# A change to a kernel

A Trainium2 kernel in Tile for eight cores. Each change is traced through the code before it is run; then its result is given, and at the end why.

## The inputs

From the reference program:

~~~python
kernel_name = 'mk_decoder_preln_d1_seqx_r8_f1b4e3'
~~~

The reference program's inputs, by name, type and shape, before any split over the cores:

~~~text
x: bfloat16 [32, 128, 128]
ctx_1024: bfloat16 [32, 128, 128]
L0_attn_Wq: bfloat16 [128, 128]
L0_attn_bq: bfloat16 [128]
L0_attn_Wk: bfloat16 [128, 128]
L0_attn_bk: bfloat16 [128]
L0_attn_Wv: bfloat16 [128, 128]
L0_attn_bv: bfloat16 [128]
L0_attn_Wo: bfloat16 [128, 128]
L0_attn_bo: bfloat16 [128]
L0_xattn_Wq: bfloat16 [128, 128]
L0_xattn_bq: bfloat16 [128]
L0_xattn_Wk: bfloat16 [128, 128]
L0_xattn_bk: bfloat16 [128]
L0_xattn_Wv: bfloat16 [128, 128]
L0_xattn_bv: bfloat16 [128]
L0_ffn_centroids: bfloat16 [8, 128]
L0_ffn_w1: bfloat16 [8, 128, 512]
L0_ffn_b1: bfloat16 [8, 512]
L0_ffn_w2: bfloat16 [8, 512, 128]
L0_ffn_b2: bfloat16 [8, 128]
L0_ffn_gamma: bfloat16 [8, 128]
L0_ffn_beta: bfloat16 [8, 128]
~~~

## The kernel

This version passes the check below. Parts that the changes do not touch are left out, as marked.

~~~python
from concourse import bass, mybir
F32 = mybir.dt.float32
F16 = mybir.dt.float16
BF = mybir.dt.bfloat16
AF = mybir.ActivationFunctionType
ALU = mybir.AluOpType
AX = mybir.AxisListType
EPS = 1e-5
B = 4
E = 8
CAP = 128
def input_shard_spec():
    s = (("core_a", "core_b", "hbm"), None, None)
    return {"x": s, "ctx_1024": s}
def run_interleaved(gens):
    t = 0
    live = list(gens)
    while live:
        nxt = []
        for s, g in live:
            if s <= t:
                try:
                    next(g)
                except StopIteration:
                    continue
            nxt.append((s, g))
        live = nxt
        t += 1
def kernel(tc, ins, outs):
    nc = tc.nc
    out = outs[0]
    with (
        tc.sbuf_pool(name="const", bufs=1) as cp,
        tc.sbuf_pool(name="work", bufs=4) as wp,
        tc.psum_pool(name="ps", bufs=1) as pp,
    ):
        def big():
# ... lines 38 to 55 stand in the diff
            t = cp.tile(shape, dt, name=name)
            eng.dma_start(out=t[:], in_=src)
            return t
        nc.scalar.preload_act_table_set("natural_log_exp_and_others")
        x = ld(nc.sync, "x", ins["x"].rearrange("b s d -> s b d"), [128, B, 128])
        wq = ld(nc.sync, "wq", ins["L0_attn_Wq"][:, :], [128, 128])
        wk = ld(nc.sync, "wk", ins["L0_attn_Wk"][:, :], [128, 128])
        bq = ld(nc.scalar, "bq", col("L0_attn_bq"), [128, 1])
        wo = ld(nc.sync, "wo", ins["L0_attn_Wo"][:, :], [128, 128])
        wv = ld(nc.sync, "wv", ins["L0_attn_Wv"][:, :], [128, 128])
        bv = ld(nc.scalar, "bv", col("L0_attn_bv"), [128, 1])
        bob = ld(nc.scalar, "bob", row("L0_attn_bo").broadcast_to([128, 128]), [128, 128])
        ctx = ld(nc.sync, "ctx", ins["ctx_1024"].rearrange("b s d -> s b d"), [128, B, 128])
        xwk = ld(nc.sync, "xwk", ins["L0_xattn_Wk"][:, :], [128, 128])
        xwv = ld(nc.sync, "xwv", ins["L0_xattn_Wv"][:, :], [128, 128])
        xwq = ld(nc.sync, "xwq", ins["L0_xattn_Wq"][:, :], [128, 128])
        w1 = ld(nc.sync, "w1", ins["L0_ffn_w1"].rearrange("e d f -> d e f"), [128, E, 512])
        w2 = ld(nc.sync, "w2", ins["L0_ffn_w2"].rearrange("e (p c) d -> p e c d", c=4), [128, E, 4, 128])
        ident = cp.tile([128, 128], BF, name="ident")
        nc.vector.memset(ident[:], 0.0)
        nc.gpsimd.affine_select(out=ident[:], in_=ident[:], compare_op=ALU.not_equal, fill=1.0, base=0,
                                pattern=[[-1, 128]], channel_multiplier=1)
        ones = cp.tile([128, 128], BF, name="ones")
# ... lines 79 to 85 stand in the diff
        nc.gpsimd.affine_select(out=hm4[:], in_=hm4[:], compare_op=ALU.is_ge, fill=0.0, base=0,
                                pattern=[[-8, 4], [-32, 4]], channel_multiplier=1)
        nc.gpsimd.affine_select(out=hm4[:], in_=hm4[:], compare_op=ALU.is_ge, fill=0.0, base=7,
                                pattern=[[8, 4], [32, 4]], channel_multiplier=-1)
        identf = cp.tile([128, 128], F32, name="identf")
        nc.vector.tensor_copy(identf[:], ident[:])
        lt = cp.tile([128, 128], BF, name="lt")
        nc.gpsimd.affine_select(out=lt[:], in_=ones[:], compare_op=ALU.is_gt, fill=0.0, base=0,
                                pattern=[[1, 128]], channel_multiplier=-1)
        xbk = ld(nc.gpsimd, "xbk", col("L0_xattn_bk"), [128, 1])
        xbq = ld(nc.gpsimd, "xbq", col("L0_xattn_bq"), [128, 1])
        xbvb = ld(nc.gpsimd, "xbvb", row("L0_xattn_bv").broadcast_to([128, 128]), [128, 128])
# ... lines 98 to 106 left out
        iota = cp.tile([128, E * CAP], F16, name="iota")
        nc.gpsimd.iota(iota[:], pattern=[[1, E * CAP]], base=1, channel_multiplier=0,
                       allow_small_or_imprecise_dtypes=True)
        iotap = cp.tile([128, E], F32, name="iotap")
        nc.gpsimd.iota(iotap[:], pattern=[[CAP, E]], base=1, channel_multiplier=1,
# ... lines 112 to 115 left out
        nc.gpsimd.iota(crz[0:1, 1, :], pattern=[[CAP, E]], base=0, channel_multiplier=0,
                       allow_small_or_imprecise_dtypes=True)
        va = cp.tile([128, B, 16, 9], BF, name="va")
        nc.vector.memset(va[:], 1.0)
        sel = cp.tile([128, E, 128], BF, name="sel")
        nc.vector.tensor_scalar(out=sel[:], in0=ident[:, 0:8].unsqueeze(2).broadcast_to([128, E, 128]),
                                scalar1=1.0 / 128, scalar2=None, op0=ALU.mult)
        hm1 = cp.tile([128, 4], F32, name="hm1")
        nc.vector.tensor_reduce(out=hm1[:], in_=hm4[:], axis=AX.X, op=ALU.add)
        A = cp.tile([128, 128], BF, name="A")
        ac = cp.tile([128, 1], F32, name="ac")
        Bv = cp.tile([128, 128], BF, name="Bv")
        cvo = cp.tile([128, 128], F32, name="cvo")
# ... lines 129 to 162 stand in the diff
        yT = cp.tile([128, B, 128], BF, name="yT")
        vo = cp.tile([128, B, 128], BF, name="vo")
        x1 = cp.tile([128, B, 128], F32, name="x1")
        SC = 1.0 / (128.0 ** 0.5)
        SX = 1.0 / (8.0 ** 0.5)
# ... lines 168 to 226 stand in the diff
        w3 = cp.tile([128, 3, 128], BF, name="w3")
        KT = cp.tile([128, B, 128], BF, name="KT")
        ctxT = cp.tile([128, B, 128], BF, name="ctxT")
        def prep_ctx():
            p = big()[:, 0:256].bitcast(BF).rearrange("p (k d) -> p k d", k=4)
            for k, t in enumerate((xwk, xwv, xwq)):
                nc.tensor.transpose(p[:, k, :], t[:], ident[:])
            nc.scalar.copy(w3[:], p[:, 0:3, :])
            nc.gpsimd.tensor_copy(xbf[:, 0:1], xbk[:])
            nc.gpsimd.tensor_copy(xbf[:, 1:2], xbq[:])
            yield
            p = big()[:, 0:256].bitcast(BF).rearrange("p (k d) -> p k d", k=4)
            for b in range(B):
                nc.tensor.transpose(p[:, b, :], ctx[:, b, :], ident[:])
            nc.scalar.copy(ctxT[:], p[:])
            yield
            p = big()
            nc.tensor.matmul(p[:], w3[:, 0, :], ctxT[:], start=True, stop=True)
            nc.scalar.activation(KT[:].rearrange("p b k -> p (b k)"), p[:], AF.Identity, bias=xbf[:, 0:1])
            p = big()[:].rearrange("p (b d) -> p b d", b=B)
            for b in range(B):
                nc.tensor.matmul(p[:, b, :], ctxT[:, b, :], w3[:, 1, :], start=True, stop=True)
            yield
            for c in range(4):
                nc.gpsimd.tensor_scalar(out=KTm[:, c, :, :], in0=KT[:], scalar1=hm1[:, c:c + 1], scalar2=0.0,
                                        op0=ALU.mult, op1=ALU.add)
            for b in range(B):
                nc.vector.tensor_tensor(out=va[:, b, :, 0:8], in0=p[:, b, :].rearrange("p (h i) -> p h i", i=8),
                                        in1=xbvb[:].rearrange("p (h i) -> p h i", i=8), op=ALU.add)
                yield
        w1p = cp.tile([128, E, 4, 128], BF, name="w1p")
        cpT = cp.tile([128, E], F32, name="cpT")
        def prep_ffn():
            cm = cp.tile([8, 2], F32, name="cm")
            cst = cp.tile([8, 6], F32, name="cst")
            nc.vector.bn_stats(out=cst[:], in_=cent[:])
            nc.vector.bn_aggr(out=cm[:], in_=cst[:])
# ... lines 264 to 270 stand in the diff
            nc.gpsimd.tensor_tensor(out=gb[:, 1, :], in0=bet[:], in1=gam[:], op=ALU.subtract)
            for k in range(2):
                nc.tensor.transpose(p[:, 8 + 8 * k:16 + 8 * k], gb[:, k, :], identf[:8, :8])
            nc.vector.tensor_copy(cpT[:], p[:, 0:8])
            gT = cp.tile([128, 2, 8], F32, name="gT")
            nc.vector.tensor_copy(gT[:, 0, :], p[:, 8:16])
            nc.vector.tensor_scalar(out=gT[:, 1, :], in0=p[:, 16:24], scalar1=1.0 / 128, scalar2=None, op0=ALU.mult)
            nc.gpsimd.tensor_scalar(out=b2z[:], in0=b2z[:], scalar1=128.0, scalar2=0.0, op0=ALU.mult, op1=ALU.add)
            yield
            for e in range(E):
                p = big()
                M = wp.tile([128, 128], BF, name="M")
                nc.gpsimd.tensor_scalar(out=M[:], in0=ident[:], scalar1=gT[:, 0, e:e + 1],
                                        scalar2=gT[:, 1, e:e + 1], op0=ALU.mult, op1=ALU.add)
                nc.tensor.matmul(p[:], M[:], w1[:, e, :], start=True, stop=False)
                nc.tensor.matmul(p[:], sel[:, e, :], b1z[:], start=False, stop=True)
                (nc.scalar.copy if e % 2 == 0 else nc.vector.tensor_copy)(
                    w1p[:, e, :, :].rearrange("p c f -> p f c"), p[:].rearrange("p (f c) -> p f c", c=4))
                yield
# ... lines 290 to 299 stand in the diff
        rzx = cp.tile([128, B, 16], F32, name="rzx")
        st = {}
        def exps(b, qb, ee):
            for j in range(4):
                p = big()
                for c in range(4):
                    nc.tensor.matmul(p[:, 128 * c:128 * c + 128], KTm[32 * j:32 * j + 32, c, b, :],
                                     qb[32 * j:32 * j + 32, :], start=True, stop=True, tile_position=(32 * j, 0))
                nc.scalar.activation(ee[:, 4 * j:4 * j + 4, :], p[:].rearrange("p (c q) -> p c q", q=128), AF.Exp,
                                     scale=SX)
        def exps_safe(b, qb, ee):
            for j in range(4):
                p = big()
                nc.tensor.matmul(p[:], qb[32 * j:32 * j + 32, :], KTm[32 * j:32 * j + 32, :, b, :], start=True,
                                 stop=True, tile_position=(32 * j, 0))
                nm = wp.tile([128, 4], F32, name="nm")
                nc.vector.tensor_reduce(out=nm[:], in_=p[:].rearrange("p (c k) -> p c k", k=128), axis=AX.X,
                                        op=ALU.max)
                nc.vector.tensor_scalar(out=nm[:], in0=nm[:], scalar1=-SX, scalar2=None, op0=ALU.mult)
                pn = wp.tile([128, 4, 128], BF, name="pn")
                for c in range(4):
                    nc.scalar.activation(pn[:, c, :], p[:, 128 * c:128 * c + 128], AF.Exp, bias=nm[:, c:c + 1],
                                         scale=SX)
                t = big()[:, 0:256].bitcast(BF).rearrange("p (c q) -> p c q", c=4)
# ... lines 324 to 405 stand in the diff
        Gov = cp.tile([128, B, NO * CAP], BF, name="Gov")
        pvb = cp.tile([128, B, 128], F16, name="pvb")
        ov = cp.tile([128, 4, 8], F32, name="ov")
        zer = cp.tile([128, 8], F32, name="zer")
        nc.vector.memset(zer[:], 0.0)
        eov = cp.tile([128, 4], F32, name="eov")
        eoi = cp.tile([128, 4], mybir.dt.int32, name="eoi")
        oho = cp.tile([128, B, 8], F32, name="oho")
        pvv = cp.tile([128, B, 8], F32, name="pvv")
        pov = cp.tile([128, B], F32, name="pov")
        GT = cp.tile([128, NB, B * 128], BF, name="GT")
        xsT = cp.tile([128, NB, CAP], BF, name="xsT")
        ys = cp.tile([128, NB, 128], BF, name="ys")
        mine = cp.tile([128, B, 128], BF, name="mine")
        def new_rk():
            rk = acc()[:, 0:16 * (B + 1)].rearrange("p (b t e) -> p b t e", t=2, e=8)
            nc.tensor.matmul(rk, ones[:], crz[:].unsqueeze(1).broadcast_to([128, B + 1, 2, 8]), start=True, stop=True,
                             skip_group_check=True)
            st["rk"] = rk
        def overflow():
            tot = st["rk"][:, B, 0, :]
            nc.vector.tensor_scalar(out=ov[:, 0, :], in0=tot, scalar1=128.5, scalar2=None, op0=ALU.is_gt)
            nc.vector.scalar_tensor_tensor(out=ov[:, 0, :], in0=tot, scalar=256.5, in1=ov[:, 0, :], op0=ALU.is_gt,
                                           op1=ALU.add)
            nc.vector.scalar_tensor_tensor(out=ov[:, 0, :], in0=tot, scalar=384.5, in1=ov[:, 0, :], op0=ALU.is_gt,
                                           op1=ALU.add)
            nc.vector.tensor_tensor_scan(out=ov[:, 1, :], data0=ov[:, 0, :], data1=zer[:], initial=0.0, op0=ALU.add,
                                         op1=ALU.add)
            nc.vector.scalar_tensor_tensor(out=ov[:, 2, :], in0=ov[:, 0, :], scalar=-1.0, in1=ov[:, 1, :],
                                           op0=ALU.mult, op1=ALU.add)
            yield
# ... lines 437 to 443 stand in the diff
                nc.vector.tensor_scalar(out=ov[:, 3, :], in0=ov[:, 1, :], scalar1=o + 0.5, scalar2=0.0, op0=ALU.is_lt,
                                        op1=ALU.add, accum_out=eov[:, o:o + 1])
            nc.vector.tensor_scalar(out=eoi[:, 0:NO], in0=eov[:, 0:NO], scalar1=float(E - 1), scalar2=None,
                                    op0=ALU.min)
            yield
            st["eregs"] = [nc.values_load(eoi[0:1, o:o + 1], engines=[mybir.EngineType.PE], min_val=0, max_val=E - 1,
                                          skip_runtime_bounds_check_because="clamped to E - 1 just above")
                           for o in range(NO)]
            nc.vector.tensor_reduce(out=pov[:], in_=pvv[:], axis=AX.X, op=ALU.add)
            yield
            p = big()
            for b in range(B):
                nc.vector.tensor_scalar(out=Gov[:, b, :], in0=iota[:, 0:NO * CAP], scalar1=pov[:, b:b + 1],
                                        scalar2=None, op0=ALU.is_equal)
                nc.tensor.transpose(p[:, 128 * b:128 * b + 128], pov[:, b:b + 1].broadcast_to([128, 128]), identf[:])
            nc.scalar.copy(pvb[:].rearrange("p b t -> p (b t)"), p[:])
            yield
            g = big()
            for b in range(B):
                nc.tensor.matmul(g[:, 0:NO * CAP], xh1[:, b, :], Gov[:, b, :], start=(b == 0), stop=(b == B - 1))
            nc.scalar.copy(xsT[:, E:NB, :], g[:, 0:NO * CAP].rearrange("p (e s) -> p e s", e=NO))
            yield
        def gather():
            for half in range(2):
                g = big()
                for b in range(B):
                    nc.tensor.matmul(g[:], xh1[:, b, :], G[:, b, 512 * half:512 * half + 512], start=(b == 0),
                                     stop=(b == B - 1))
                nc.scalar.copy(xsT[:, 4 * half:4 * half + 2, :].rearrange("p e s -> p (e s)"), g[:, 0:256])
                nc.vector.tensor_copy(xsT[:, 4 * half + 2:4 * half + 4, :].rearrange("p e s -> p (e s)"),
                                      g[:, 256:512])
                yield
        def expert(k):
# ... lines 477 to 479 left out
                SL = sel[:, k, :]
            else:
                r = st["eregs"][k - E]
                W1 = lambda c: w1p[:, bass.ds(r, 1), c, :]
                W2 = lambda c: w2[:, bass.ds(r, 1), c, :]
                SL = sel[:, bass.ds(r, 1), :]
            h = big()
            for c in range(4):
                nc.tensor.matmul(h[:, 128 * c:128 * c + 128], W1(c), xsT[:, k, :], start=True, stop=True)
# ... lines 489 to 495 stand in the diff
            pb = posbc if k < E else pvb
            nc.vector.tensor_scalar(out=GT[:, k, :], in0=pb[:].rearrange("p b t -> p (b t)"),
                                    scalar1=iotap[:, k % E:k % E + 1], scalar2=None, op0=ALU.is_equal)
            nc.vector.tensor_copy(ys[:, k, :], p[:, 0:128])
            yield
            y = st["y"]
            for b in range(B):
                nc.tensor.matmul(y[:, b, :], GT[:, k, 128 * b:128 * b + 128], ys[:, k, :],
                                 start=(k == 0 and b == 0), stop=(k == NB - 1), skip_group_check=True)
            yield
        def experts():
            st["y"] = acc()[:].rearrange("p (b d) -> p b d", b=B)
            run_interleaved([(k, expert(k)) for k in range(NB)])
            y = st["y"]
            for b in range(B):
                nc.vector.scalar_tensor_tensor(out=mine[:, b, :], in0=y[:, b, :], scalar=alpha[:, b:b + 1],
                                               in1=sf[:, b, :], op0=ALU.mult, op1=ALU.add)
        good = cp.tile([128, 2, B * 16], F32, name="good")
        goodb = cp.tile([128, B * 16], BF, name="goodb")
        flag = cp.tile([128, 1], F32, name="flag")
        flagi = cp.tile([128, 1], mybir.dt.int32, name="flagi")
        LO, HI = 1e-25, 1e25
        def guard():
            z = rzx[:].rearrange("p b h -> p (b h)")
# ... lines 520 to 550 stand in the diff
            cc.remote_dma_broadcast_einops(every[:], mine[:].rearrange("p b d -> p (b d)"), remote_sem=recv,
                                           repeat="R p f -> S p R f")
            cc.wait_inc(recv, 16, acquire=[every[:]])
        nc.sync.dma_start(out=out.rearrange("(r b) s d -> s r b d", r=8),
                          in_=every[:].rearrange("p r (b d) -> p r b d", b=B))
~~~

## The check

Each version is built for the chip and then run in the instruction-level simulator with its race detector on. The run must end, and the outputs must be finite and agree with the reference within bounds. A version can fail by a data race, a semaphore race, a deadlock, NaN or inf, wrong values, a read of memory that it has not written, or a refusal by the build. The simulator fills memory that was never written with NaN and refuses most reads of bytes that still belong to an earlier tile. Tile gives a tile its slot at its first write; tiles of one tag take their slots in the order in which the code first writes them, while other ready work may be reordered; a deadlock over slots is found when the kernel is built.

## Change 1, to the kernel above

~~~diff
--- before.py
+++ after.py
@@ -38,18 +38,11 @@
             return pp.tile([128, 512], F32, name="big", bufs=4)
         def acc():
             return pp.tile([128, 512], F32, name="acc", bufs=1)
-        bank = [pp.tile([128, 512], F32, name=f"bank{i}", bufs=1) for i in range(3)]
-        turn = {}
-        def ring(key, slots):
-            k = turn.get(key, 0)
-            turn[key] = k + 1
-            return slots[k % len(slots)]
-        sp = lambda: ring("sp", [bank[0][:, 128 * i:128 * i + 128] for i in range(4)])
-        sm = lambda: ring("sm", [bank[1][:, 128 * i:128 * i + 128] for i in range(4)])
-        smb = lambda: sm()[:, 0:64].bitcast(BF)
-        po = lambda: ring("po", [bank[2][:, 144 * i:144 * i + 144] for i in range(3)])
-        aff = lambda: ring("aff", [bank[2][:, 432 + 24 * i:456 + 24 * i] for i in range(3)])
-        l2 = lambda: ring("l2", bank)
+        def sm():
+            return pp.tile([128, 512], F32, name="sm", bufs=3)
+        def pair(p, dt=F32):
+            p = p[:, 0:256] if dt is F32 else p[:, 0:128].bitcast(dt)
+            return p.rearrange("p (k d) -> p k d", k=2)
         col = lambda n: ins[n].rearrange("(p o) -> p o", o=1)
         row = lambda n: ins[n].rearrange("(o p) -> o p", o=1)
         def ld(eng, name, src, shape, dt=BF):
@@ -79,7 +72,7 @@
         nc.vector.memset(ones[:], 1.0)
         eps = cp.tile([128, 1], F32, name="eps")
         nc.vector.memset(eps[:], EPS)
-        mhalf = cp.tile([128, 1], F32, name="mhalf")
+        mhalf = cp.tile([128, 2], F32, name="mhalf")
         nc.vector.memset(mhalf[:], -0.5)
         hm4 = cp.tile([128, 4, 4], BF, name="hm4")
         nc.vector.memset(hm4[:], 1.0)
@@ -129,34 +122,33 @@
         xb = cp.tile([128, B, 128], F32, name="xb")
         woT = cp.tile([128, 128], BF, name="woT")
         def prep_self():
-            p = po()
+            p = sm()
             nc.tensor.matmul(p[:, 0:128], wq[:], wk[:], start=True, stop=True)
             nc.tensor.matmul(p[:, 128:129], wk[:], bq[:], start=True, stop=True)
             nc.scalar.copy(A[:], p[:, 0:128])
-            nc.vector.tensor_copy(ac[:], p[:, 128:129])
-            yield
-            p = smb()
-            nc.tensor.transpose(p[:], wo[:], ident[:])
-            nc.scalar.copy(woT[:], p[:])
+            nc.scalar.copy(ac[:], p[:, 128:129])
+            yield
+            p = sm()[:, 0:64].bitcast(BF)
+            nc.tensor.transpose(p, wo[:], ident[:])
+            nc.scalar.copy(woT[:], p)
             yield
             p = sm()
-            nc.tensor.matmul(p[:], wv[:], woT[:], start=True, stop=True)
-            nc.scalar.copy(Bv[:], p[:])
-            yield
-            p = sm()
-            nc.tensor.matmul(p[:], bv[:].broadcast_to([128, 128]), woT[:], start=True, stop=True)
-            nc.vector.tensor_tensor(out=cvo[:], in0=p[:], in1=bob[:], op=ALU.add)
+            nc.tensor.matmul(p[:, 0:128], wv[:], woT[:], start=True, stop=True)
+            nc.tensor.matmul(p[:, 128:256], bv[:].broadcast_to([128, 128]), woT[:], start=True, stop=True)
+            nc.vector.tensor_copy(Bv[:], p[:, 0:128])
+            nc.vector.tensor_tensor(out=cvo[:], in0=p[:, 128:256], in1=bob[:], op=ALU.add)
             yield
             for b in range(B):
                 nc.gpsimd.tensor_tensor(out=xb[:, b, :], in0=x[:, b, :], in1=cvo[:], op=ALU.add)
                 yield
         def stats(src, tag):
-            st = wp.tile([128, 6], F32, name="bst" + tag)
-            nc.vector.bn_stats(out=st[:], in_=src)
-            mv = wp.tile([128, 2], F32, name="bmv" + tag)
-            nc.vector.bn_aggr(out=mv[:], in_=st[:])
-            r = wp.tile([128, 1], F32, name="rs" + tag)
-            nc.scalar.activation(r[:], mv[:, 1:2], AF.Ln, bias=eps[:])
+            mv = wp.tile([128, 2, 2], F32, name="bmv" + tag)
+            for i in range(2):
+                st = wp.tile([128, 6], F32, name="bst" + tag)
+                nc.vector.bn_stats(out=st[:], in_=src[:, i, :])
+                nc.vector.bn_aggr(out=mv[:, i, :], in_=st[:])
+            r = wp.tile([128, 2], F32, name="rs" + tag)
+            nc.scalar.activation(r[:], mv[:, :, 1], AF.Ln, bias=eps[:])
             nc.scalar.activation(r[:], r[:], AF.Exp, scale=-0.5)
             return mv, r
         xnT = cp.tile([128, B, 128], BF, name="xnT")
@@ -168,59 +160,74 @@
         def layernorm_T(src, tag):
             mv, r = stats(src, tag)
             yield
-            xn = wp.tile([128, 128], BF, name="xn" + tag)
-            nc.vector.tensor_scalar(out=xn[:], in0=src, scalar1=mv[:, 0:1], scalar2=r[:], op0=ALU.subtract,
-                                    op1=ALU.mult)
-            yield
-            p = smb()
-            nc.tensor.transpose(p[:], xn[:], ident[:])
+            xn = wp.tile([128, 2, 128], BF, name="xn" + tag)
+            for i in range(2):
+                nc.vector.tensor_scalar(out=xn[:, i, :], in0=src[:, i, :], scalar1=mv[:, i, 0:1],
+                                        scalar2=r[:, i:i + 1], op0=ALU.subtract, op1=ALU.mult)
+            yield
+            p = pair(sm(), BF)
+            for i in range(2):
+                nc.tensor.transpose(p[:, i, :], xn[:, i, :], ident[:])
             return p
-        def self_attn(b):
-            p = yield from layernorm_T(x[:, b, :], "a")
-            nc.scalar.copy(xnT[:, b, :], p[:])
-            yield
-            p = sm()
-            nc.tensor.matmul(p[:], A[:], xnT[:, b, :], start=True, stop=True)
-            nc.scalar.activation(yT[:, b, :], p[:], AF.Identity, bias=ac[:])
-            yield
-            s = sp()
-            nc.tensor.matmul(s[:], yT[:, b, :], xnT[:, b, :], start=True, stop=True)
-            p = sm()
-            nc.tensor.matmul(p[:], xnT[:, b, :], Bv[:], start=True, stop=True)
-            yield
-            m8 = wp.tile([128, 4, 8], F32, name="m8")
-            sw = wp.tile([128, 128], F32, name="sw")
-            nc.vector.max(out=m8[:, 0, :], in_=s[:])
-            nmx = wp.tile([128, 1], F32, name="nmx")
-            nc.gpsimd.tensor_scalar(out=nmx[:], in0=m8[:, 0, 0:1], scalar1=-SC, scalar2=None, op0=ALU.mult)
-            nc.scalar.copy(vo[:, b, :], p[:])
-            yield
+        def self_attn(g):
+            bs = slice(2 * g, 2 * g + 2)
+            p = yield from layernorm_T(x[:, bs, :], "a")
+            nc.scalar.copy(xnT[:, bs, :], p)
+            yield
+            p = pair(sm())
+            nc.tensor.matmul(p, A[:], xnT[:, bs, :], start=True, stop=True)
+            nc.scalar.activation(yT[:, bs, :], p, AF.Identity, bias=ac[:])
+            yield
+            p = pair(sm())
+            for i in range(2):
+                nc.tensor.matmul(p[:, i, :], yT[:, 2 * g + i, :], xnT[:, 2 * g + i, :], start=True, stop=True)
+            s = wp.tile([128, 2, 128], F32, name="s")
+            nc.scalar.copy(s[:], p)
+            yield
+            p = pair(sm())
+            for i in range(2):
+                nc.tensor.matmul(p[:, i, :], xnT[:, 2 * g + i, :], Bv[:], start=True, stop=True)
+            m8 = wp.tile([128, 2, 4, 8], F32, name="m8")
+            sw = wp.tile([128, 2, 128], F32, name="sw")
+            nmx = wp.tile([128, 2], F32, name="nmx")
+            for i in range(2):
+                nc.vector.max(out=m8[:, i, 0, :], in_=s[:, i, :])
+            nc.gpsimd.tensor_scalar(out=nmx[:], in0=m8[:, :, 0, 0], scalar1=-SC, scalar2=None, op0=ALU.mult)
+            nc.scalar.copy(vo[:, bs, :], p)
+            yield
+            ex = wp.tile([128, 2, 128], F32, name="ex")
             src = s
-            ex = wp.tile([128, 128], F32, name="ex")
             for k in range(3):
-                nc.vector.match_replace(out=sw[:], in_to_replace=m8[:, k, :], in_values=src[:], imm_value=-3.0e38)
-                if k == 0:
-                    nc.scalar.activation(ex[:], s[:], AF.Exp, bias=nmx[:], scale=SC)
-                yield
-                nc.vector.max(out=m8[:, k + 1, :], in_=sw[:])
+                for i in range(2):
+                    nc.vector.match_replace(out=sw[:, i, :], in_to_replace=m8[:, i, k, :], in_values=src[:, i, :],
+                                            imm_value=-3.0e38)
+                    if k == 0:
+                        nc.scalar.activation(ex[:, i, :], s[:, i, :], AF.Exp, bias=nmx[:, i:i + 1], scale=SC)
+                yield
+                for i in range(2):
+                    nc.vector.max(out=m8[:, i, k + 1, :], in_=sw[:, i, :])
                 src = sw
                 yield
-            pt = wp.tile([128, 128], BF, name="pt")
-            z = wp.tile([128, 1], F32, name="z")
-            nc.vector.scalar_tensor_tensor(out=pt[:], in0=s[:], scalar=m8[:, 3, 7:8], in1=ex[:], op0=ALU.is_ge,
-                                           op1=ALU.mult, accum_out=z[:])
-            rz = wp.tile([128, 1], F32, name="rz")
-            yield
+            pt = wp.tile([128, 2, 128], BF, name="pt")
+            z = wp.tile([128, 2], F32, name="z")
+            for i in range(2):
+                nc.vector.scalar_tensor_tensor(out=pt[:, i, :], in0=s[:, i, :], scalar=m8[:, i, 3, 7:8],
+                                               in1=ex[:, i, :], op0=ALU.is_ge, op1=ALU.mult, accum_out=z[:, i:i + 1])
+            rz = wp.tile([128, 2], F32, name="rz")
             nc.vector.reciprocal(rz[:], z[:])
-            p = smb()
-            nc.tensor.transpose(p[:], pt[:], ident[:])
-            ptT = wp.tile([128, 128], BF, name="ptT")
-            nc.scalar.copy(ptT[:], p[:])
-            yield
-            o = sm()
-            nc.tensor.matmul(o[:], ptT[:], vo[:, b, :], start=True, stop=True)
-            nc.vector.scalar_tensor_tensor(out=x1[:, b, :], in0=o[:], scalar=rz[:], in1=xb[:, b, :], op0=ALU.mult,
-                                           op1=ALU.add)
+            yield
+            p = pair(sm(), BF)
+            for i in range(2):
+                nc.tensor.transpose(p[:, i, :], pt[:, i, :], ident[:])
+            ptT = wp.tile([128, 2, 128], BF, name="ptT")
+            nc.scalar.copy(ptT[:], p)
+            yield
+            p = pair(sm())
+            for i in range(2):
+                nc.tensor.matmul(p[:, i, :], ptT[:, i, :], vo[:, 2 * g + i, :], start=True, stop=True)
+            for i in range(2):
+                nc.vector.scalar_tensor_tensor(out=x1[:, 2 * g + i, :], in0=p[:, i, :], scalar=rz[:, i:i + 1],
+                                               in1=xb[:, 2 * g + i, :], op0=ALU.mult, op1=ALU.add)
             yield
         xbf = cp.tile([128, 2], F32, name="xbf")
         KTm = cp.tile([128, 4, B, 128], BF, name="KTm")
@@ -264,7 +271,7 @@
             cc = cp.tile([8, 128], F32, name="cc")
             nc.vector.tensor_scalar(out=cc[:], in0=cent[:], scalar1=cm[:, 0:1], scalar2=None, op0=ALU.subtract)
             yield
-            p = aff()
+            p = sm()
             nc.tensor.transpose(p[:, 0:8], cc[:], identf[:8, :8])
             gb = cp.tile([8, 2, 128], F32, name="gb")
             nc.gpsimd.tensor_copy(gb[:, 0, :], gam[:])
@@ -290,10 +297,10 @@
         x2 = cp.tile([128, B, 128], F32, name="x2")
         sf = cp.tile([128, B, 128], F32, name="sf")
         alpha = cp.tile([128, B], F32, name="alpha")
-        amax = cp.tile([128, B, 8], F32, name="amax")
+        amax = cp.tile([128, B], F32, name="amax")
         oneh = cp.tile([128, B, 2, 8], BF, name="oneh")
         ohm = cp.tile([128, B, 8], BF, name="ohm")
-        rank = cp.tile([128, B, 8], F32, name="rank")
+        rank = cp.tile([128, B, 2, 8], F32, name="rank")
         xh1 = cp.tile([128, B, 128], BF, name="xh1")
         G = cp.tile([128, B, E * CAP], BF, name="G")
         posbc = cp.tile([128, B, 128], F16, name="posbc")
@@ -324,82 +331,96 @@
                 for c in range(4):
                     nc.tensor.transpose(t[:, c, :], pn[:, c, :], ident[:])
                 nc.scalar.copy(ee[:, 4 * j:4 * j + 4, :], t)
-        def xattn(b, safe=False):
-            p = yield from layernorm_T(x1[:, b, :], "b")
-            xT = wp.tile([128, 128], BF, name="xT")
-            nc.scalar.copy(xT[:], p[:])
-            yield
-            p = sm()
-            nc.tensor.matmul(p[:], w3[:, 2, :], xT[:], start=True, stop=True)
-            qb = wp.tile([128, 128], BF, name="qb")
-            nc.scalar.activation(qb[:], p[:], AF.Identity, bias=xbf[:, 1:2])
-            yield
-            ee = wp.tile([128, 16, 128], BF, name="ee")
-            (exps_safe if safe else exps)(b, qb, ee)
-            yield
-            o = po()[:, 0:144].rearrange("p (h i) -> p h i", i=9)
-            for h in range(16):
-                nc.tensor.matmul(o[:, h, :], ee[:, h, :], va[:, b, h, :], start=True, stop=True)
-            nc.vector.reciprocal(rzx[:, b, :], o[:, :, 8])
-            yield
-            ox = wp.tile([128, 16, 8], F32, name="ox")
-            nc.vector.tensor_tensor(out=ox[:], in0=o[:, :, 0:8],
-                                    in1=rzx[:, b, :].unsqueeze(2).broadcast_to([128, 16, 8]), op=ALU.mult)
-            yield
-            nc.vector.tensor_tensor(out=x2[:, b, :], in0=ox[:].rearrange("p h i -> p (h i)"), in1=x1[:, b, :],
-                                    op=ALU.add)
-            yield
-            p = sm()
-            nc.tensor.transpose(p[:], x2[:, b, :], identf[:])
-            x2T = wp.tile([128, 128], F32, name="x2T")
-            nc.scalar.copy(x2T[:], p[:])
-            mv, r1 = stats(x2[:, b, :], "c")
-            yield
-            t3 = wp.tile([128, 6], F32, name="t3")
-            nc.gpsimd.tensor_scalar(out=t3[:, 0:1], in0=mv[:, 1:2], scalar1=1.0 + EPS, scalar2=EPS * EPS, op0=ALU.mult,
-                                    op1=ALU.add)
-            nc.gpsimd.tensor_tensor(out=t3[:, 0:1], in0=t3[:, 0:1], in1=mhalf[:], op=ALU.pow)
-            nc.gpsimd.tensor_scalar(out=t3[:, 1:2], in0=mv[:, 0:1], scalar1=-1.0, scalar2=None, op0=ALU.mult)
-            nc.gpsimd.tensor_scalar(out=t3[:, 2:3], in0=t3[:, 1:2], scalar1=t3[:, 0:1], scalar2=1.0, op0=ALU.mult,
-                                    op1=ALU.add)
-            nc.gpsimd.tensor_scalar(out=xh1[:, b, :], in0=x2[:, b, :], scalar1=t3[:, 0:1], scalar2=t3[:, 2:3],
-                                    op0=ALU.mult, op1=ALU.add)
-            p = aff()
-            nc.tensor.matmul(p[:, 0:8], x2T[:], cpT[:], start=True, stop=True)
-            nc.vector.max(out=amax[:, b, :], in_=p[:, 0:8])
-            yield
-            nc.vector.tensor_scalar(out=oneh[:, b, :, :], in0=p[:, 0:8].unsqueeze(1).broadcast_to([128, 2, 8]),
-                                    scalar1=amax[:, b, 0:1], scalar2=None, op0=ALU.is_ge)
+        def xattn(g, safe=False):
+            bs = slice(2 * g, 2 * g + 2)
+            p = yield from layernorm_T(x1[:, bs, :], "b")
+            xT = wp.tile([128, 2, 128], BF, name="xT")
+            nc.scalar.copy(xT[:], p)
+            yield
+            p = pair(sm())
+            nc.tensor.matmul(p, w3[:, 2, :], xT[:], start=True, stop=True)
+            qb = wp.tile([128, 2, 128], BF, name="qb")
+            nc.scalar.activation(qb[:], p, AF.Identity, bias=xbf[:, 1:2])
+            yield
+            ees = []
+            for i in range(2):
+                ee = wp.tile([128, 16, 128], BF, name="ee")
+                (exps_safe if safe else exps)(2 * g + i, qb[:, i, :], ee)
+                ees.append(ee)
+                yield
+            o = sm()[:, 0:288].rearrange("p (b h i) -> p b h i", b=2, i=9)
+            for i in range(2):
+                for h in range(16):
+                    nc.tensor.matmul(o[:, i, h, :], ees[i][:, h, :], va[:, 2 * g + i, h, :], start=True, stop=True)
+            nc.vector.reciprocal(rzx[:, bs, :], o[:, :, :, 8])
+            ox = wp.tile([128, 2, 16, 8], F32, name="ox")
+            for i in range(2):
+                nc.vector.tensor_tensor(out=ox[:, i, :, :], in0=o[:, i, :, 0:8],
+                                        in1=rzx[:, 2 * g + i, :].unsqueeze(2).broadcast_to([128, 16, 8]), op=ALU.mult)
+            yield
+            for i in range(2):
+                nc.vector.tensor_tensor(out=x2[:, 2 * g + i, :], in0=ox[:, i, :, :].rearrange("p h i -> p (h i)"),
+                                        in1=x1[:, 2 * g + i, :], op=ALU.add)
+            yield
+            p = pair(sm())
+            for i in range(2):
+                nc.tensor.transpose(p[:, i, :], x2[:, 2 * g + i, :], identf[:])
+            x2T = wp.tile([128, 2, 128], F32, name="x2T")
+            nc.scalar.copy(x2T[:], p)
+            mv, r1 = stats(x2[:, bs, :], "c")
+            yield
+            t3 = wp.tile([128, 6, 2], F32, name="t3")
+            gp = lambda o, i0, s1, s2=None, o0=ALU.mult, o1=ALU.add: nc.gpsimd.tensor_scalar(
+                out=o, in0=i0, scalar1=s1, scalar2=s2, op0=o0, **({} if s2 is None else {"op1": o1}))
+            gt = lambda o, i0, i1, op=ALU.mult: nc.gpsimd.tensor_tensor(out=o, in0=i0, in1=i1, op=op)
+            gp(t3[:, 0, :], mv[:, :, 1], 1.0 + EPS, EPS * EPS)
+            gt(t3[:, 0, :], t3[:, 0, :], mhalf[:], ALU.pow)
+            gp(t3[:, 1, :], mv[:, :, 0], -1.0)
+            gt(t3[:, 2, :], t3[:, 1, :], t3[:, 0, :])
+            gp(t3[:, 2, :], t3[:, 2, :], 1.0, o0=ALU.add)
+            for i in range(2):
+                gp(xh1[:, 2 * g + i, :], x2[:, 2 * g + i, :], t3[:, 0, i:i + 1], t3[:, 2, i:i + 1])
+            p = sm()[:, 0:16].rearrange("p (b e) -> p b e", b=2)
+            for i in range(2):
+                nc.tensor.matmul(p[:, i, :], x2T[:, i, :], cpT[:], start=True, stop=True)
+            nc.vector.tensor_reduce(out=amax[:, bs], in_=p, axis=AX.X, op=ALU.max)
+            for i in range(2):
+                nc.vector.tensor_scalar(out=oneh[:, 2 * g + i, :, :],
+                                        in0=p[:, i, :].unsqueeze(1).broadcast_to([128, 2, 8]),
+                                        scalar1=amax[:, 2 * g + i:2 * g + i + 1], scalar2=None, op0=ALU.is_ge)
             yield
             rk = st["rk"]
-            nc.tensor.matmul(rk[:, b, :, :], lt[:], oneh[:, b, :, :], start=False, stop=True, skip_group_check=True)
-            nc.tensor.matmul(rk[:, b + 1:B + 1, :, :], ones[:],
-                             oneh[:, b, :, :].unsqueeze(1).broadcast_to([128, B - b, 2, 8]), start=False, stop=True,
-                             skip_group_check=True)
-            pos = wp.tile([128, 1], F32, name="pos")
-            junk = wp.tile([128, 8], F32, name="junk")
-            nc.vector.scalar_tensor_tensor(out=ohm[:, b, :], in0=rk[:, b, 0, :], scalar=float(CAP),
-                                           in1=oneh[:, b, 0, :], op0=ALU.is_lt, op1=ALU.mult)
-            nc.vector.scalar_tensor_tensor(out=junk[:], in0=rk[:, b, 1, :], scalar=0.0, in1=ohm[:, b, :], op0=ALU.add,
-                                           op1=ALU.mult, accum_out=pos[:])
-            nc.scalar.copy(rank[:, b, :], rk[:, b, 0, :])
-            yield
-            nc.vector.tensor_scalar(out=G[:, b, :], in0=iota[:], scalar1=pos[:], scalar2=None, op0=ALU.is_equal)
-            p = sm()
-            nc.tensor.transpose(p[:], pos[:].broadcast_to([128, 128]), identf[:])
-            nc.scalar.copy(posbc[:, b, :], p[:])
-            yield
-            nc.gpsimd.tensor_scalar(out=t3[:, 3:4], in0=r1[:], scalar1=1.0, scalar2=None, op0=ALU.add)
-            nc.gpsimd.tensor_scalar(out=t3[:, 4:5], in0=t3[:, 1:2], scalar1=r1[:], scalar2=None, op0=ALU.mult)
-            nc.gpsimd.tensor_scalar(out=sf[:, b, :], in0=x2[:, b, :], scalar1=t3[:, 3:4], scalar2=t3[:, 4:5],
-                                    op0=ALU.mult, op1=ALU.add)
-            nc.gpsimd.tensor_scalar(out=t3[:, 5:6], in0=amax[:, b, 0:1], scalar1=r1[:], scalar2=-1.0, op0=ALU.mult,
-                                    op1=ALU.mult)
-            en = wp.tile([128, 1], F32, name="en")
-            nc.scalar.activation(en[:], t3[:, 5:6], AF.Exp)
-            yield
-            nc.gpsimd.tensor_scalar(out=en[:], in0=en[:], scalar1=1.0, scalar2=None, op0=ALU.add)
-            nc.vector.reciprocal(alpha[:, b:b + 1], en[:])
+            for b in range(2 * g, 2 * g + 2):
+                nc.tensor.matmul(rk[:, b, :, :], lt[:], oneh[:, b, :, :], start=False, stop=True,
+                                 skip_group_check=True)
+                nc.tensor.matmul(rk[:, b + 1:B + 1, :, :], ones[:],
+                                 oneh[:, b, :, :].unsqueeze(1).broadcast_to([128, B - b, 2, 8]), start=False,
+                                 stop=True, skip_group_check=True)
+            pos = wp.tile([128, 2], F32, name="pos")
+            junk = wp.tile([128, 2, 8], F32, name="junk")
+            nc.vector.scalar_tensor_tensor(out=ohm[:, bs, :], in0=rk[:, bs, 0, :], scalar=float(CAP),
+                                           in1=oneh[:, bs, 0, :], op0=ALU.is_lt, op1=ALU.mult)
+            nc.vector.tensor_copy(rank[:, bs, :], rk[:, bs, :, :])
+            nc.vector.tensor_tensor(out=junk[:], in0=rank[:, bs, 1, :], in1=ohm[:, bs, :], op=ALU.mult)
+            nc.vector.tensor_reduce(out=pos[:], in_=junk[:], axis=AX.X, op=ALU.add)
+            yield
+            p = pair(sm())
+            for i in range(2):
+                nc.vector.tensor_scalar(out=G[:, 2 * g + i, :], in0=iota[:], scalar1=pos[:, i:i + 1], scalar2=None,
+                                        op0=ALU.is_equal)
+                nc.tensor.transpose(p[:, i, :], pos[:, i:i + 1].broadcast_to([128, 128]), identf[:])
+            nc.scalar.copy(posbc[:, bs, :], p)
+            yield
+            gp(t3[:, 3, :], r1[:], 1.0, o0=ALU.add)
+            gt(t3[:, 4, :], t3[:, 1, :], r1[:])
+            for i in range(2):
+                gp(sf[:, 2 * g + i, :], x2[:, 2 * g + i, :], t3[:, 3, i:i + 1], t3[:, 4, i:i + 1])
+            gt(t3[:, 5, :], amax[:, bs], r1[:])
+            en = wp.tile([128, 2], F32, name="en")
+            nc.scalar.activation(en[:], t3[:, 5, :], AF.Exp, scale=-1.0)
+            yield
+            gp(en[:], en[:], 1.0, o0=ALU.add)
+            nc.vector.reciprocal(alpha[:, bs], en[:])
             yield
         NO = 3
         NB = E + NO
@@ -437,7 +458,7 @@
             nc.gpsimd.tensor_scalar(out=ov[:, 2, :], in0=ov[:, 2, :], scalar1=128.0, scalar2=-127.0, op0=ALU.mult,
                                     op1=ALU.add)
             nc.gpsimd.tensor_tensor(out=oho[:], in0=oneh[:, :, 0, :], in1=ohm[:], op=ALU.subtract)
-            nc.gpsimd.tensor_tensor(out=pvv[:], in0=rank[:], in1=ov[:, 2, :].unsqueeze(1).broadcast_to([128, B, 8]),
+            nc.gpsimd.tensor_tensor(out=pvv[:], in0=rank[:, :, 0, :], in1=ov[:, 2, :].unsqueeze(1).broadcast_to([128, B, 8]),
                                     op=ALU.add)
             nc.gpsimd.tensor_tensor(out=pvv[:], in0=pvv[:], in1=oho[:], op=ALU.mult)
             for o in range(NO):
@@ -489,7 +510,7 @@
             hT = wp.tile([128, 4, CAP], BF, name="hT")
             nc.scalar.activation(hT[:].rearrange("p c s -> p (c s)"), h[:], AF.Relu)
             yield
-            p = l2()
+            p = sm()
             for c in range(4):
                 nc.tensor.matmul(p[:, 0:128], hT[:, c, :], W2(c), start=(c == 0), stop=False)
             nc.tensor.matmul(p[:, 0:128], SL, b2z[:], start=False, stop=True)
@@ -520,31 +541,25 @@
             nc.gpsimd.tensor_scalar(out=good[:, 0, :], in0=z, scalar1=LO, scalar2=None, op0=ALU.is_ge)
             nc.gpsimd.tensor_scalar(out=good[:, 1, :], in0=z, scalar1=HI, scalar2=None, op0=ALU.is_le)
             nc.gpsimd.tensor_tensor(out=goodb[:], in0=good[:, 0, :], in1=good[:, 1, :], op=ALU.mult)
-            p = l2()
+            p = sm()
             nc.tensor.matmul(p[:, 0:B * 16], ones[:], goodb[:], start=True, stop=True)
             nc.vector.tensor_reduce(out=flag[:], in_=p[:, 0:B * 16], axis=AX.X, op=ALU.add)
             nc.vector.tensor_copy(flagi[:], flag[:])
-        if True:
-            gens = [(0, prep_self())]
-            gens += [(0, self_attn(0)), (0, self_attn(1)), (1, self_attn(2)), (1, self_attn(3))]
-            gens += [(6, prep_ctx()), (13, prep_ffn())]
-            gens += [(17 + 3 * b, xattn(b)) for b in range(B)]
+        new_rk()
+        gens = [(0, prep_self()), (0, self_attn(0)), (1, self_attn(1)), (4, prep_ctx()), (9, prep_ffn())]
+        gens += [(13, xattn(0)), (16, xattn(1))]
+        run_interleaved(gens)
+        run_interleaved([(0, gather()), (0, overflow())])
+        guard()
+        experts()
+        fr = nc.values_load(flagi[0:1, 0:1], min_val=0, max_val=1 << 20,
+                            skip_runtime_bounds_check_because="only compared with a constant")
+        with tc.If(fr < 128 * B * 16):
             new_rk()
-            run_interleaved(gens)
-        if True:
+            for g in range(2):
+                run_interleaved([(0, xattn(g, safe=True))])
             run_interleaved([(0, gather()), (0, overflow())])
-            guard()
             experts()
-        fr = nc.values_load(flagi[0:1, 0:1], min_val=0, max_val=1 << 20,
-                            skip_runtime_bounds_check_because="only compared with 0")
-        with tc.If(fr < 128 * B * 16):
-            if True:
-                new_rk()
-                for b in range(B):
-                    run_interleaved([(0, xattn(b, safe=True))])
-            if True:
-                run_interleaved([(0, gather()), (0, overflow())])
-                experts()
         every = cp.tile([128, 8, B * 128], BF, name="every")
         with tc.collective(replica_groups=[list(range(8))], shared_outs=[every[:]], sems=1) as cc:
             (recv,) = cc.sems
~~~

### Trace

1. The diff, hunk by hunk.
 - Allocators: `bank0..2` and their rings go; tag `sm` (bufs=3, one bank each) and the view helper `pair` come in.
 - `mhalf` becomes [128, 2].
 - `prep_self`: its three kinds of scratch become `sm`; `Bv` and `cvo` share one tile.
 - `stats`: handles two blocks; `mv` is [128,2,2], `r` is [128,2].
 - `layernorm_T`, `self_attn(g)`: work on pairs of batches; scores are copied to an SBUF tile `s`; the yields are rearranged.
 - `prep_ffn`: `aff()` becomes `sm()`.
 - `amax` becomes [128,B] and `rank` becomes [128,B,2,8].
 - `xattn(g)`: works on pairs, with new `t3`, `pos`, `junk`, `en` shapes.
 - `overflow`: reads `rank[:, :, 0, :]`.
 - `expert`, `guard`: `l2()` becomes `sm()`.
 - Schedule: starts are 0, 0, 1, 4, 9 and 13, 16; the `If` body loops over two groups.

2. PSUM banks. `big` takes 4, `acc` 1, `sm` 3, which is 8 banks of 2 KiB, exactly what the Trainium skill's PSUM page gives per partition. The widest `sm` use is `[:, 0:288]` fp32, 1152 bytes of 2048, so the space fits.

3. Can `sm` deadlock with 3 slots? Every `sm()` tile has its writers and readers between two yields: `p = yield from layernorm_T(...)` returns straight after the transposes and is copied at once; `o` is read by `reciprocal` and both `tensor_tensor` before the next `yield`; in `prep_ffn` the copies into `cpT` and `gT` come before its `yield`. No generator holds one across a turn in the printed lines, so a later tile waits only on earlier code.

4. `wp` tags, bufs=4. `ee` is made twice per `xattn`, four in all for g = 0, 1, and later ones wait for readers that stand earlier in the code. `bst` is consumed by `bn_aggr` immediately. No cycle appears.

5. `pair` with BF: `p[:, 0:128].bitcast(dt)` has 256 two-byte elements, split k=2, d=128. Unit-step runs of 128 elements starting at bytes 0 and 256 satisfy the PSUM page's rule for 2-byte transposes.

6. Two `start=True` matmuls in one `sm` bank, for instance `p[:, 0:128]` then `p[:, 128:256]`: the second clears the first's bits, but not its data, and nothing accumulates onto the first afterwards. Closed.

7. Rank accumulation. `new_rk` writes all 80 columns with `start=True`. For g=0, b=0 adds `lt` to rk[0] and `ones` to rk[1:5] (four blocks, matching `B - b` = 4); b=1 adds to rk[1] and rk[2:5]; then rk[0:2] is read. For g=1, b=3 ends with rk[4:5], one block. The sums equal the old ones.

8. Arithmetic. `t3[:, 2]` is -mean*rstd then +1, formerly one fused instruction. `en` is Exp(-(amax*r1)), with the sign moved into `scale=-1.0`. `pos` is the sum of `rank[:,bs,1,:]*ohm`, as before. GpSimd reads only SBUF operands here (`mv`, `r1`, `amax`, `x2`); the PSUM reads of `rk` and `p` are on Vector. Values agree.

9. The schedule needs a count, since a generator's code order is the dependency order. `run_interleaved` resumes a generator once per tick from t = s. `self_attn(0)`, s=0:
 - t=0 `stats`; t=1 `xn`; t=2 transposes and `xnT`; t=3 `yT`; t=4 scores and `s`; t=5 `vo`, `nmx`.
 - the k loop has two yields a trip: t=6, 7 for k=0; t=8, 9 for k=1; t=10, 11 for k=2.
 - t=12 `pt`, `z`, `rz`; t=13 transposes and `ptT`; t=14 the last matmuls and `out=x1[:, 2 * g + i, :]`.

 So x1[:, 0:2] is first written at t=14.

10. Does `xattn(0)` start after that? `gens += [(13, xattn(0)), (16, xattn(1))]`. At t=13 its first resume runs `layernorm_T(x1[:, bs, :], "b")`, whose first statement is `stats`, so `nc.vector.bn_stats(out=st[:], in_=src[:, i, :])` is issued on x1[:, 0:2] at t=13. No yield lies in front of it. Within tick 13 `self_attn(0)` precedes it in the list, but that resume only makes `ptT`. The read therefore stands one tick ahead of the only write.

11. Could another line have filled x1? It is `x1 = cp.tile([128, B, 128], F32, name="x1")`, with no memset printed, and only `self_attn` writes it. Tile orders by the code's order, so it would make the later write wait on this read rather than the reverse. Before the change, `self_attn(0)` also reached x1 at t=14, while the first `xattn` started at 17, leaving margin.

12. The other group: `self_attn(1)`, s=1, writes x1[:, 2:4] at t=15, and `xattn(1)` starts at 16, so it is in order. This bears out the counting: only group 0 is early.

13. Remaining starts. `xb` is complete at t=6, before t=14. `Bv` is written at t=2 and read at t=5. `prep_ctx` from 4 gives `w3` at t=4, `KTm` and va[0] at t=7, va[3] at t=10, ahead of `xattn` use at t≥16. `prep_ffn` from 9 gives `cpT` at t=10. All precede their readers.

14. Weighing. The single fault is `bn_stats` on x1[:, 0:2] with no earlier write. It is fixed by code order, so it holds on every schedule. The bytes have no writer before that read, and the tile has no slot yet, since a slot comes with the first write. NaN would follow downstream if the read were let through, but the unwritten read is met first. The forecast is a failure by a read of memory never written.

Verdict before the run: it reads memory that it has not written, or goes out of bounds (chance of passing: 4 in 100).

### Result

The version read memory that it had not written, or went out of bounds.

~~~text
concourse.bass_interp.WorkerFailure: Worker process crashed during simulation: 1 (exit code 1), 2 (exit code 1), 4 (exit code 1), 5 (exit code 1), 6 (exit code 1), 7 (exit code 1), 8 (exit code 1)
Worker 1 raised RuntimeError: Attempt to read data for sbuf tensor x1_192 (id: 50) accessed memory that's uninitialized
(The other workers' errors are in this exception's `raised`, and on stderr.)
~~~

## Trying a fix

Steps 9 and 10 found it: `x1_192` in the message is the tile `x1`, read by `bn_stats` at tick 13, before its write at tick 14. The entry `(13, xattn(0))` needs a start after that write; 15 gives the one-tick margin that `(16, xattn(1))` already has.

~~~diff
--- before.py
+++ after.py
@@ -548,5 +548,5 @@
         new_rk()
         gens = [(0, prep_self()), (0, self_attn(0)), (1, self_attn(1)), (4, prep_ctx()), (9, prep_ffn())]
-        gens += [(13, xattn(0)), (16, xattn(1))]
+        gens += [(15, xattn(0)), (16, xattn(1))]
         run_interleaved(gens)
         run_interleaved([(0, gather()), (0, overflow())])
~~~

`xattn(0)` now first reads `x1[:, 0:2]` at tick 15, after the write at 14. Group 0 still updates `rk` one tick before group 1. The groups overlap more: four `ee` tiles fill exactly four slots, and each `sm` tile is consumed within its resume, so no slot cycle is expected. No tile is added. The remaining risk is a fault in the paired arithmetic or the `If` body that the early read hid. Chance of passing: 90 in 100.

The patched version passed the check.

The run confirms that starting `xattn(0)` after the write of `x1[:, 0:2]` lets this version pass; the patched version was not run on a chip. The patch cures the fault and gives up two ticks of the early start. A start at 14 would also be in order, since `(0, self_attn(0))` stands earlier in the list. Delaying `xattn(0)` is the only place mended, and group 1 already read after its write.

## Why change 1 failed

The rule is in the code: `run_interleaved` resumes a generator started at s once per tick from t = s, and Tile takes dependencies in code order. A read issued ahead of the write therefore does not wait for it. Before the change the start `17 + 3 * b` protected this read.

A chip would be harmed too: the mean and variance of batches 0 and 1 would come from leftover SBUF bytes, and the later write could not mend them (not run).

The trace in hindsight. Steps 9 and 10 decided it, and both hold when recounted, as do the margin in step 11, group 1 in step 12 and the preparation ticks in step 13. In step 8 the words "on Vector" fit only `rk` and the 16-column `p`: the other `p` tiles of `xattn` are copied by Scalar, as in `nc.scalar.copy(posbc[:, bs, :], p)`, which may read PSUM as well. The result settles the doubt in step 11, whether some other line filled `x1` first: none did. It also shows that the build let the read through and the simulator refused it. Step 3 limited its claim about `sm` to the printed lines. The simulator pass of the patched version agrees with steps 2 to 8 on banks, tags and arithmetic, which that version keeps.

To carry over. Where generators are started at hand-picked ticks and a change alters their yields or starts, count the yields up to each producer's write and compare with the tick of the consumer's first read, for every group; chaining consumer after producer removes the count.
